# A change to a kernel

A Trainium2 kernel in raw Bass. Each change is traced through the code before it is run; then its result is given, and at the end why.

## The inputs

From the reference program:

~~~python
kernel_name = 'mk_gnn_ffn_d4_gnn_r64_41c606'
~~~

The reference program's inputs, by name, type and shape:

~~~text
x: float32 [128, 512]
src: int32 [2048]
dst: int32 [2048]
edge_weight: float32 [2048]
L0_gnn_emb_1: float32 [512, 128]
L0_gnn_emb_2: float32 [512, 128]
L0_gnn_alpha_p: float32 [1]
L0_gnn_beta_p: float32 [1]
L0_ffn_Wg: float32 [512, 8]
L0_ffn_W1: float32 [8, 512, 1024]
L0_ffn_b1: float32 [8, 1024]
L0_ffn_W2: float32 [8, 1024, 512]
L0_ffn_b2: float32 [8, 512]
L1_gnn_eps: float32 []
L1_gnn_W1: float32 [512, 512]
L1_gnn_b1: float32 [512]
L1_gnn_W2: float32 [512, 512]
L1_gnn_b2: float32 [512]
L1_gnn_gamma: float32 [512]
L1_gnn_beta: float32 [512]
L1_ffn_Wr: float32 [512, 8]
L1_ffn_br: float32 [8]
L1_ffn_W1: float32 [8, 512, 32]
L1_ffn_b1: float32 [8, 32]
L1_ffn_W2: float32 [8, 32, 512]
L1_ffn_b2: float32 [8, 512]
L2_gnn_gate_W: float32 [512, 4]
L2_gnn_gate_b: float32 [4]
L2_gnn_Wl: float32 [4, 2, 512, 512]
L2_gnn_bl: float32 [4, 2, 512]
L2_gnn_Wr: float32 [4, 2, 512, 512]
L2_ffn_rw: float32 [7, 512]
L2_ffn_rb: float32 [7]
L2_ffn_w1: float32 [8, 512, 2048]
L2_ffn_b1: float32 [8, 2048]
L2_ffn_w2: float32 [8, 2048, 512]
L2_ffn_b2: float32 [8, 512]
L3_gnn_Wq: float32 [512, 512]
L3_gnn_Wk: float32 [512, 512]
L3_gnn_Wv: float32 [512, 512]
L3_gnn_Wo: float32 [512, 512]
L3_gnn_ln1_g: float32 [512]
L3_gnn_ln1_b: float32 [512]
L3_gnn_ln2_g: float32 [512]
L3_gnn_ln2_b: float32 [512]
L3_gnn_W1: float32 [512, 32]
L3_gnn_b1: float32 [32]
L3_gnn_W2: float32 [32, 512]
L3_gnn_b2: float32 [512]
L3_ffn_gate_w: float32 [8, 512]
L3_ffn_w1: float32 [8, 1024, 512]
L3_ffn_w2: float32 [8, 512, 1024]
L3_ffn_sg_gate: float32 [1024, 512]
L3_ffn_sg_up: float32 [1024, 512]
L3_ffn_sg_down: float32 [512, 1024]
~~~

## The kernel

This version passes the check below. Parts that the changes do not touch are left out, as marked.

~~~python
from contextlib import ExitStack
import concourse.bass as bass
from concourse import mybir
P = 128
D = 512
KC = D // P
NE = 2048
EC = NE // P
RAW_SLOTS = 8
SPLIT_SLOTS = 4
WIDE_SLOTS = 4
# ... lines 12 to 17 stand in the diff
E8 = 8
E4 = 4
HEADS = 8
DK = D // HEADS
# ... lines 22 to 29 left out
AX_X = mybir.AxisListType.X
G_L0F = 0
G_L1G = G_L0F + 32
G_L2G = G_L1G + 2
G_L2F = G_L2G + 16
G_L3G = G_L2F + 64
G_L3F = G_L3G + 4
CHUNKS = G_L3F + 38
class Pipe:
    def __init__(self, tag, g0, n, per_expert, turned, summed, act, lead=0, biased=None, widened=None, rounded=0, routed=1):
        self.tag, self.g0, self.n, self.U = tag, g0, n, per_expert
        self.turned = turned
        self.summed = summed
        self.act, self.lead = act, lead
        self.biased, self.widened = biased, widened
        self.rounded, self.routed = rounded, routed
    def chunk(self, s):
        if self.lead:
            return self.g0 + 2 * s if s <= self.n else self.g0 + 2 * self.n + (s - self.n)
        if s < 2:
# ... lines 50 to 59 stand in the diff
NORMED = ["l0g", "l0f", "l1g", "l1g_out", "l1f", "l2g", "l2f", "l3g", "l3g_mid", "l3g_out", "l3f"]
LAYERS = [t for t in NORMED if "_" not in t]
PRODUCTS = [t for t in LAYERS if t not in ("l0g", "l1f")]
STAGES = {
# ... lines 64 to 67 left out
    "logits": ["l0f", "l1f", "l2g", "l2f", "l3f"],
    "max": ["l0f", "l2g", "l3f"], "exp": ["l0g", "l0f", "l2g", "l3f"],
    "gates": ["l0f", "l1f", "l2g", "l2f"],
    "gT": ["l0f", "l1f", "l2f"], "gTs": ["l0f", "l1f", "l2f"],
    "seed": ["l0f", "l2f"],
}
def nth(stage, tag):
    return STAGES[stage].index(tag) + 1
# ... lines 76 to 81 left out
def gnn_ffn_kernel(nc, A, out):
    with ExitStack() as ctx:
        def sb(name, shape, dt=F32):
            return ctx.enter_context(nc.sbuf_tensor(name, shape, dt))
# ... lines 86 to 88 left out
        def sm(name):
            if name not in named:
                named[name] = ctx.enter_context(nc.semaphore("s_" + name))
            return named[name]
# ... lines 93 to 95 left out
        X = sb("X", [P, D])
        XN = sb("XN", [P, D])
        XT = sb("XT", [P, KC, P])
# ... lines 99 to 103 left out
        aggT_hi = sb("aggT_hi", [P, 2, KC, P], F32R)
        aggT_lo = sb("aggT_lo", [P, 2, KC, P], F32R)
        bias_hl = sb("bias_hl", [P, D], F32R)
        bias_wide = sb("bias_wide", [P, WIDE_SLOTS, D])
# ... lines 108 to 114 stand in the diff
        iota_t = sb("iota_t", [P, P])
        ident = sb("ident", [P, P])
        c_sd = sb("c_sd", [P, P])
        c_ds = sb("c_ds", [P, P])
# ... lines 119 to 134 left out
        l3b1 = sb("l3b1", [32, 1])
        fT = sb("fT", [33, P])
        scal = sb("scal", [P, 3])
# ... lines 138 to 143 stand in the diff
        rstd = sb("rstd", [P, 2])
        mhalf = sb("mhalf", [P, 1])
# ... lines 146 to 152 stand in the diff
        weight_hot = affine[:].rearrange("p c n -> p (c n)").rearrange("p (k n) -> p k n", n=P)
        diag = agg1
        mat_1 = c_ds
# ... lines 156 to 165 left out
        wt = [bank("wt0"), bank("wt1")]
        ms = bank("ms")
        turned = [tp, wt[0]]
# ... lines 169 to 178 left out
        y_summed = sm("y_summed")
        widened = sm("widened")
        bias_seeded = sm("bias_seeded")
        dve_link = sm("dve_link")
        def wait_rounded(engine, g, quarters=4, it=None):
            engine.wait_ge(w_hi_ready, at(4 * g + quarters, 32, it))
        def wait_split(engine, g, quarters=4, it=None):
            engine.wait_ge(w_lo_ready, at(4 * g + quarters, 32, it))
        def l0_bias_row(e):
            third, p = divmod(e - WIDE_SLOTS // 2, 3)
# ... lines 189 to 191 left out
        def wide_loads(queue, name):
            for s in range(WIDE_SLOTS):
                e, part = divmod(s, 2 if name[:2] == "L0" else 4)
                queue.dma_start(bias_wide[:, s], A[name][e, part * D:(part + 1) * D].partition_broadcast(P)).then_inc(
# ... lines 196 to 198 left out
        def _(sp):
            sp.dma_start(ends_i[:].rearrange("p n k -> p (n k)"), A["edges"]).then_inc(sm("edges_in"), 16)
            sp.dma_start(scal[:], A["scalars"].partition_broadcast(P)).then_inc(sm("scal_in"), 16)
            def small(dst, src, sem):
                sp.dma_start(dst, src).then_inc(sm(sem), 16)
# ... lines 204 to 216 stand in the diff
                if g == RAW_SLOTS:
                    small(wr1[:], A["L1_ffn_Wr"], "routers_in")
                    small(wg2[:], A["L2_gnn_gate_W"], "routers_in")
                    small(rwT[:, 0, :, 0:7], A["L2_ffn_rw"], "routers_in")
                    small(rwT[:, 1], A["L3_ffn_gate_w"], "routers_in")
                    small(rbias[:, 0, :], A["L1_ffn_br"].partition_broadcast(P), "rbias_in")
                    small(rbias[:, 1, 0:E4], A["L2_gnn_gate_b"].partition_broadcast(P), "rbias_in")
                    small(rbias[:, 2, 0:7], A["L2_ffn_rb"].partition_broadcast(P), "rbias_in")
                    for i, name in enumerate(("L1_gnn_b1", "L1_gnn_b2")):
                        small(brow[32 * i:32 * i + 1, :], A[name].rearrange("(a n) -> a n", a=1), "brow_in")
                    small(brow[64:65, 0:E8 * H1], A["L1_ffn_b1"].rearrange("(a e) n -> a (e n)", a=1), "brow_in")
                    small(affine[:, 0], A["L1_gnn_gamma"].partition_broadcast(P), "affine_l1")
                    small(affine[:, 1], A["L1_gnn_beta"].partition_broadcast(P), "affine_l1")
                    small(affine[:, 2:4], A["L1_ffn_W2"], "l1f_w2")
                    small(l3w1[:], A["L3_gnn_W1"], "l3_small_in")
                    small(l3b1[:], A["L3_gnn_b1"].rearrange("(n a) -> n a", a=1), "l3_small_in")
                if g == RAW_SLOTS + 2:
                    sp.wait_ge(sm("l0g_x12"), 1)
                    small(side[:], A["L1_ffn_W1"], "l1f_w1")
            def load(g, it=None):
                if it is None and g <= RAW_SLOTS + 2:
                    early_loads(g)
                if g >= RAW_SLOTS or it is not None:
                    wait_split(sp, g - RAW_SLOTS, 4, it)
                sp.dma_start(raw[:, g % RAW_SLOTS].rearrange("p c n -> p (c n)"),
                             A["chunks"][at(g, RAW_SLOTS, it)]).then_inc(landed[g % RAW_SLOTS], 16)
# ... lines 243 to 249 left out
            sp.wait_ge(sm("x_left"), 3)
            sp.dma_start(out[:, COL_HALVES[0]], X[:, COL_HALVES[0]]).then_inc(sm("out_written"), 16)
            sp.wait_ge(y_summed, L3F.summed + L3F.n // 2)
            sp.dma_start(out[:, COL_HALVES[1]], X[:, COL_HALVES[1]]).then_inc(sm("out_written"), 16)
            sp.wait_ge(sm("out_written"), 32)
        @block.gpsimd
        def _(pool):
            n = [0]
            def link(ins):
                n[0] += 1
                ins.then_inc(sm("pool_link"), 1)
                pool.wait_ge(sm("pool_link"), n[0])
            link(pool.memset(ident[:], 0.0))
            link(pool.affine_select(out=ident[:], in_=ident[:], compare_op=ALU.not_equal, fill=1.0, base=0,
                                    pattern=[[-1, P]], channel_multiplier=1))
# ... lines 265 to 271 stand in the diff
            inv_std("l0g")
            pool.wait_ge(sm("src_ready"), EC)
            link(pool.memset(tri[:], 1.0))
# ... lines 275 to 277 left out
            link(pool.memset(fT[:], 1.0))
            link(pool.memset(half[:], 1.0))
            link(pool.affine_select(out=half[:, 0:1], in_=half[:, 0:1], compare_op=ALU.is_gt, fill=0.0, base=-7,
# ... lines 281 to 286 stand in the diff
                n = pipe.widened + s - WIDE_SLOTS
                if n > 0:
                    pool.wait_ge(widened, n)
                pool.wait_ge(bias_seeded, pipe.biased + s - WIDE_SLOTS + 1)
# ... lines 291 to 296 stand in the diff
                    if pipe is L0F:
                        pool.wait_ge(sm("l0_bias_in"), 16 * (E8 - WIDE_SLOTS // 2))
                    else:
                        pool.wait_ge(sm("l2_bias_in"), 16 * (E8 - WIDE_SLOTS // 4))
                    pool.wait_ge(sm("rstd"), nth("rstd", tag))
                    for s in range(WIDE_SLOTS, pipe.n):
                        widen(pipe, s)
                    pool.wait_ge(widened, pipe.widened + pipe.n - WIDE_SLOTS)
                    link(pool.memset(mhalf[:], -0.5))
        @block.scalar
        def _(act):
            def small(dst, src, sem):
                act.dma_start(dst, src).then_inc(sm(sem), 16)
            small(X[:], A["x"], "x_in")
            small(side[:], A["L0_gnn_emb"], "emb_in")
# ... lines 312 to 338 left out
            def round_turned(ready, bank_ap, dst, done):
                act.wait_ge(sm(ready), 1)
                act.activation(dst, bank_ap[:].rearrange("p (c n) -> p c n", n=P), ACT.Copy).then_inc(sm(done), 1)
            def round_halves(ready, dst, done):
                for part in range(2):
                    act.wait_ge(sm(ready), part + 1)
                    copy_turned(part, dst).then_inc(sm(done), 1)
            def pipeline(pipe, after0):
                def step(s, it=None):
# ... lines 348 to 362 left out
                    if pipe.biased is not None and s + 2 < pipe.n:
                        seed_bias(pipe, s + 2, it)
                    if s == 1 and pipe.routed == 1 and not pipe.lead:
                        after0()
                def activate(s, it=None):
                    act.wait_ge(chunk_done, at(pipe.chunk(s) + 1, 8, it))
                    if pipe.lead == 0:
                        act.activation(h[:, s % 2], pre[s % 2][:], pipe.act).then_inc(h_ready, 1)
                    else:
                        if s == 0:
                            act.wait_ge(sm("rstd"), nth("rstd", pipe.tag))
                        act.activation(h[:, s % 2], pre[s % 2][:], pipe.act, scale=rstd[:, 1:2]).then_inc(
                            sm("gate_ready") if s < pipe.lead else h_ready, 1)
                def high_turned(s, it=None):
                    act.wait_ge(h_turned, at(pipe.turned + s, 4, it))
                    act.activation(hT_hi[:, (s - 1) % 2], tp[:].rearrange("p (c n) -> p c n", n=P),
# ... lines 379 to 385 stand in the diff
                for s in range(4 + 4 * loops, pipe.n + 2):
                    step(s)
            def exp_logits(tag, E):
                act.wait_ge(sm("max"), nth("max", tag))
                act.activation(row[:, 1, 0:E], row[:, 0, 0:E], ACT.Exp, bias=row[:, 7, 0:1],
                               accum_out=row[:, 7, 1:2]).then_inc(sm("exp"), 1)
            def seed_bias(pipe, s, it=None):
                if s >= 2:
                    act.wait_ge(h_ready, at(pipe.turned + s - 1, 4, it))
                if s < WIDE_SLOTS:
                    act.wait_ge(sm("wide_in"), 16 * WIDE_SLOTS * (1 if pipe is L0F else 2))
                else:
                    act.wait_ge(widened, at(pipe.widened + s - WIDE_SLOTS + 1, 4, it))
                act.activation(pre[s % 2][:], bias_wide[:, s % WIDE_SLOTS], ACT.Copy).then_inc(bias_seeded, 1)
# ... lines 400 to 434 left out
            act.wait_ge(bias_seeded, L0F.n)
            wide_loads(act, "L2_ffn_b1")
            act.wait_ge(sm("bias_zero"), 1)
            act.wait_ge(sm("half"), 1)
            act.wait_ge(sm("bl_in"), 32)
            act.activation(bias_hl[0:16, :], l2g_raw, ACT.Copy).then_inc(sm("bias_hi"), 1)
# ... lines 441 to 456 left out
            act.activation(sel_all[:], sel_cols[:].unsqueeze(2).broadcast_to([P, E8, P]), ACT.Copy).then_inc(
                sm("sel_all"), 1)
            act.wait_ge(sm("unlinked"), 1)
            act.activation(pen[:], iota_t[:], ACT.Copy, scale=MASKED)
            act.activation(ident_r[:], ident[:], ACT.Copy).then_inc(sm("ident_r"), 1)
            small_done = sm("l1f_done")
# ... lines 463 to 469 stand in the diff
                act.wait_ge(sm("l2g_agg"), s)
                act.activation(aggT_hi[:, agg_slot(s - 1)], wt[0][:].rearrange("p (c n) -> p c n", n=P),
                               ACT.Copy).then_inc(sm("l2g_agg_hi"), 1)
            g = G_L2G
            for s in range(E4 + 2):
# ... lines 475 to 488 left out
                if s >= 2:
                    round_chunk(g + AHEAD)
                    round_chunk(g + 1 + AHEAD)
                    act.wait_ge(sm("gates"), nth("gates", "l2g"))
                    if s >= 4:
                        act.wait_ge(sm("l2g_summed"), s - 3)
                    if s == E4 + 1:
                        for part, cols in enumerate(COL_HALVES):
# ... lines 497 to 500 left out
                            act.activation(weighted[:, s % 2 * D + cols.start:s % 2 * D + cols.stop],
                                           (y[s % 2], ms)[part][:, 0:D // 2], ACT.Relu, scale=gates[:, s - 2:s - 1]).then_inc(
# ... lines 503 to 505 left out
                    act.activation(weighted[:, (s % 2) * D:(s % 2 + 1) * D], y[s % 2][:], ACT.Relu,
                                   scale=gates[:, s - 2:s - 1]).then_inc(sm("l2g_out"), 1)
# ... lines 508 to 521 left out
            act.wait_ge(widened, L2F.widened + L2F.n - WIDE_SLOTS)
# ... lines 523 to 557 left out
            act.activation(fT[0:32, :], ms[0:32, 0:P], ACT.Relu, bias=l3b1[:, 0:1]).then_inc(sm("l3g_f1s"), 1)
# ... lines 559 to 563 left out
        def _(pe):
            def product(g, dst, xs_hi, xs_lo, start, stop, it=None, seeded=False, low=None, high=None, between=None):
# ... lines 566 to 569 left out
                for i, (xs, ws, k) in enumerate(passes):
# ... lines 571 to 574 left out
                    if i == 2 * KC and low is not None:
                        pe.wait_ge(low[0], low[1])
                    if i == KC and between is not None:
                        between()
                    last = pe.matmul(dst, xs[:, k], ws[:, k], start=start and i == 0,
                                     stop=stop and i == len(passes) - 1, skip_group_check=seeded)
                last.then_inc(chunk_done, 1)
            def product_halves(g, dsts, xs_hi, xs_lo, start, stop, low, first_done=None, high=None):
# ... lines 583 to 586 left out
                for part, cols in enumerate(COL_HALVES):
                    for i, (xs, ws, k) in enumerate(passes):
# ... lines 589 to 592 left out
                        if part == 0 and i == 2 * KC:
                            pe.wait_ge(low[0], low[1])
                        last = pe.matmul(dsts[part][:, 0:D // 2], xs[:, k], ws[:, k, cols], start=start and i == 0,
                                         stop=stop and i == len(passes) - 1)
                    if part == 0 and first_done is not None:
                        last.then_inc(first_done, 1)
                last.then_inc(chunk_done, 1)
            def turn(dst, src, done, n=KC):
                for c in range(n):
                    last = pe.transpose(dst[:, c * P:(c + 1) * P], src[:, c * P:(c + 1) * P], ident[:])
                last.then_inc(done, 1)
            def turn_half(src, part, done):
                for c in range(2):
                    col = (2 * part + c) * P
                    last = pe.transpose(turned[part][:, c * P:(c + 1) * P], src[:, col:col + P], ident[:])
                last.then_inc(done, 1)
            def keep_clock(n):
                for _ in range(n):
                    pe.transpose(wt[1][:, 0:P], ident[:], ident[:])
# ... lines 612 to 616 left out
            def logits(tag, w, E):
                for c in range(KC):
                    if c % 2 == 0:
                        pe.wait_ge(sm("xt32"), half_of("xt32", tag, c // 2))
                    last = pe.matmul(ms[:, 0:E], XT[:, c], w[:, c, 0:E], start=c == 0, stop=c == KC - 1)
                last.then_inc(sm("logits"), 1)
# ... lines 623 to 631 stand in the diff
                    low = None
                    high = None
                    if s == 0:
                        high = (sm("xhi"), half_of("xhi", pipe.tag, 0))
                        low = (sm("xlo"), half_of("xlo", pipe.tag, 1))
                    if s < pipe.lead:
                        product(g, pre[s % 2][:], x_hi, x_lo, True, True, low=low, high=high)
# ... lines 639 to 641 left out
                    elif s < pipe.n:
                        biased = pipe.biased is not None
                        if biased:
                            pe.wait_ge(bias_seeded, at(pipe.biased + s + 1, 4, it))
                        inner = router if s == 0 and pipe is L0F else None
                        product(g, pre[s % 2][:], x_hi, x_lo, not biased, True, it, biased, low, high, inner)
                        g += 1
# ... lines 649 to 655 stand in the diff
                        else:
                            pe.wait_ge(h_ready, at(pipe.turned + s - pipe.lead, 4, it))
                        if pipe.turned + s - 1 > 0:
                            pe.wait_ge(hT_lo_ready, at(pipe.turned + s - 1, 4, it))
                        turn(tp, h[:, (s - 1) % 2], h_turned)
                    if s >= 2:
                        pe.wait_ge(hT_hi_ready, at(pipe.turned + s - 1, 4, it))
                        if s % 2 == 0 and s >= 4:
                            pe.wait_ge(y_summed, at(pipe.summed + (s - 4) // 2, 2, it))
                        if s >= pipe.n:
                            product_halves(g, (y[((s - 2) // 2) % 2], pre[0]), hT_hi[:, s % 2], hT_lo[:, s % 2],
                                           s % 2 == 0, s % 2 == 1, (hT_lo_ready, pipe.turned + s - 1),
                                           sm(pipe.tag + "_left") if s > pipe.n else None)
# ... lines 669 to 684 stand in the diff
                for k in ks:
                    pe.wait_ge(sm("src_ready"), k + 1)
                    pe.wait_ge(sm("weight_ready"), k + 1)
# ... lines 688 to 700 left out
            for i in range(2):
                for c in range(KC):
                    last = pe.matmul(pre[i][:, 0:P], side[:, c, i * P:(i + 1) * P], XT[:, c],
                                     start=c == 0, stop=c == KC - 1)
                last.then_inc(sm("l0g_x12"), 1)
            weighted_edges(range(3, HOTS_AHEAD))
# ... lines 707 to 715 stand in the diff
            pe.transpose(ms[:, 0:P], mat_a[:], ident[:]).then_inc(sm("l0g_aT"), 1)
            counted_edges(range(COUNTS_AHEAD, COUNTS_AHEAD + 2))
            pe.wait_ge(sm("l0g_aTs"), 1)
            pe.matmul(tp[:, 0:P], mat_a[:], mat_b[:], start=True, stop=True).then_inc(sm("l0g_a2"), 1)
            pe.wait_ge(sm("l0g_diag"), 1)
            pe.matmul(wt[1][:, 0:P], mat_b[:], diag[:], start=True, stop=False)
            pe.matmul(wt[1][:, 0:P], ident[:], diag[:], start=False, stop=False)
            pe.wait_ge(sm("l0g_m1"), 1)
            pe.wait_ge(sm("l0g_a2s"), 1)
            pe.matmul(wt[1][:, 0:P], agg2[:], mat_1[:], start=False, stop=True).then_inc(sm("l0g_m3"), 1)
            pe.matmul(y[0][:, 0:P], diag[:], mat_b[:], start=True, stop=False)
            pe.matmul(y[0][:, 0:P], ident[:], diag[:], start=False, stop=False)
# ... lines 728 to 731 left out
            for bank_ap, cols in zip((wt[0], tp), COL_HALVES):
                pe.matmul(bank_ap[:, 0:D // 2], mat_5T[:], XN[:, cols], start=True, stop=True).then_inc(
                    sm("l0g_out"), 1)
            counted_edges(range(COUNTS_AHEAD + 4, EC))
            def graph_matrices(s):
                if s == L0F.n:
                    pe.wait_ge(sm("c_sd"), 1)
                    pe.transpose(ms[:, 0:P], c_sd[:], ident[:]).then_inc(sm("c_dsT"), 1)
            turn_x("l0f")
            pe.wait_ge(sm("wg0_in"), 16)
            pe.wait_ge(sm("b2_l0"), 16)
            pipeline(L0F, lambda: logits("l0f", wg0, E8), True, graph_matrices)
            pe.wait_ge(sm("brow_in"), 48)
            pe.wait_ge(y_summed, L0F.summed + L0F.n // 2 - 1)
            for bank_ap, cols in zip((pre[1], y[0]), COL_HALVES):
                pe.matmul(bank_ap[:, 0:D // 2], ones[32:33, :], brow[32:33, cols], start=True, stop=False)
            pe.wait_ge(y_summed, L0F.summed + L0F.n // 2)
# ... lines 749 to 751 left out
            for part in range(2):
                pe.wait_ge(sm("xn"), half_of("xn", "l1g", part))
                for c in range(2):
                    col = (2 * part + c) * P
                    last = pe.matmul(turned[part][:, c * P:(c + 1) * P], XN[:, col:col + P], agg1[:], start=True,
                                     stop=True)
                last.then_inc(sm("xt"), 1)
# ... lines 759 to 761 left out
            pe.transpose(ms[:, P:2 * P], mat_a[:], ident[:]).then_inc(sm("agg2T"), 1)
# ... lines 763 to 772 left out
            for c in range(KC):
                last = pe.matmul(pre[0][:, 0:256], XT[:, c], side[:, c], start=False, stop=c == KC - 1)
            last.then_inc(sm("l1f_pre"), 1)
# ... lines 776 to 779 left out
            pe.wait_ge(sm("gTs"), nth("gTs", "l1f"))
# ... lines 781 to 784 left out
            for bank_ap, cols in zip(y, COL_HALVES):
                for c in range(2):
                    last = pe.matmul(bank_ap[:, 0:D // 2], h[:, 1, c * P:(c + 1) * P], affine[:, 2 + c, cols], start=False,
                                     stop=c == 1)
                last.then_inc(sm("l1f_y"), 1)
            turn_x("l2g")
            pe.wait_ge(sm("agg2"), 1)
            for c in range(KC):
                last = pe.matmul(y[0][:, c * P:(c + 1) * P], XN[:, c * P:(c + 1) * P], agg2[:], start=True, stop=True)
            last.then_inc(sm("l2g_xagg"), 1)
# ... lines 795 to 797 left out
            for s in range(E4 + 2):
# ... lines 799 to 808 left out
                if 1 <= s <= E4:
# ... lines 810 to 815 left out
                    for c in range(KC):
                        last = pe.matmul(wt[0][:, c * P:(c + 1) * P], hs[:, c * P:(c + 1) * P], agg2[:], start=True,
                                         stop=True)
                    last.then_inc(sm("l2g_agg"), 1)
                if s >= 2:
# ... lines 821 to 835 left out
                    product(g, y[s % 2][:], hT_hi[:, s % 2], hT_lo[:, s % 2], False, False,
                            low=(sm("l2g_h_lo"), s - 1))
                    pe.wait_ge(sm("l2g_agg_hi"), s - 1)
                    product(g + 1, y[s % 2][:], aggT_hi[:, agg_slot(s - 2)], aggT_lo[:, agg_slot(s - 2)], False, True,
                            low=(sm("l2g_agg_lo"), s - 1))
                    g += 2
            turn_x("l2f")
            pe.wait_ge(sm("b2_l2"), 16)
# ... lines 844 to 854 left out
            for part in range(2):
                pe.wait_ge(sm("l3g_k"), part + 1)
                for c in range(2):
                    col = (2 * part + c) * P
                    last = pe.transpose(k_turned[part][:, c * P:(c + 1) * P], h[:, 1, col:col + P], ident[:])
                last.then_inc(sm("l3g_kT"), 1)
            def scores():
                pe.wait_ge(sm("l3g_qTs"), 1)
                for j in range(HEADS // 2):
                    if j % 2 == 0:
                        pe.wait_ge(sm("l3g_kTs"), j // 2 + 1)
                    for p in range(2):
                        rows = slice(p * DK, (p + 1) * DK)
                        last = pe.matmul(scored[p][:, j * P:(j + 1) * P],
# ... lines 869 to 871 left out
                last.then_inc(sm("l3g_scores"), 1)
            product(G_L3G + 2, y[0][:], x_hi, x_lo, True, True, between=scores)
            def turn_exps(p):
                pe.wait_ge(sm("l3g_exp"), p + 1)
                for j in range(HEADS // 2):
                    i = 4 * p + j
                    last = pe.transpose((tp, y[1])[p][:, j * P:(j + 1) * P], scratch[:, i * P:(i + 1) * P], ident[:])
                last.then_inc(sm("l3g_pT"), 1)
            probs_T = side[:].rearrange("p c n -> p (c n)")
            def weigh_values(p):
                pe.wait_ge(sm("l3g_pTs"), p + 1)
                for j in range(HEADS // 2):
                    i, hd = 4 * p + j, 2 * j + p
                    last = pe.matmul(pre[p][:, j * (DK + 1):(j + 1) * (DK + 1)], probs_T[:, i * P:(i + 1) * P],
                                     values[:, hd], start=True, stop=True)
                last.then_inc(sm("l3g_av"), 1)
# ... lines 888 to 905 left out
            for c in range(KC):
                if c % 2 == 0:
                    pe.wait_ge(sm("l3g_midTs"), c // 2 + 1)
                last = pe.matmul(ms[0:32, 0:P], l3w1[:, c], XT[:, c], start=c == 0, stop=c == KC - 1)
# ... lines 910 to 916 stand in the diff
            pe.wait_ge(sm("var"), nth("var", "l3f"))
            turn_x("l3f")
            pipeline(L3F, lambda: logits("l3f", rwT[:, 1], E8), False)
        @block.vector
        def _(dve):
            n = [0]
            def link(ins):
                n[0] += 1
                ins.then_inc(dve_link, 1)
                dve.wait_ge(dve_link, n[0])
            def chunks4(ap):
                return ap[:].rearrange("p (c n) -> p c n", n=P)
            def statistics(tag, src):
                link(dve.bn_stats(st[:], src))
                dve.bn_aggr(mv[:], st[:]).then_inc(sm("var"), 1)
                dve.wait_ge(sm("var"), nth("var", tag))
                dve.tensor_scalar(rstd[:, 0:1], mv[:, 1:2], LN_EPS, None, ALU.add).then_inc(sm("var_eps"), 1)
            def var_of_halves(tag):
                dve.bn_aggr(mv[:], st_halves[:].rearrange("p a b -> p (a b)")).then_inc(sm("var"), 1)
                dve.wait_ge(sm("var"), nth("var", tag))
                dve.tensor_scalar(rstd[:, 0:1], mv[:, 1:2], LN_EPS, None, ALU.add).then_inc(sm("var_eps"), 1)
            def centre_scale(tag, dst, src, gamma):
                dve.wait_ge(sm("var"), nth("var", tag))
# ... lines 940 to 947 left out
            def normalise_x(tag):
                dve.wait_ge(sm("rstd"), nth("rstd", tag))
# ... lines 950 to 952 left out
            def centre_x():
                for cols in COL_HALVES:
                    dve.tensor_scalar(XN[:, cols], X[:, cols], mv[:, 0:1], None, ALU.subtract).then_inc(sm("xn"), 1)
# ... lines 956 to 967 left out
            def low_turned(ready, bank_ap, hi, dst, done):
                dve.wait_ge(sm(ready), 1)
                dve.tensor_tensor(dst, chunks4(bank_ap), hi.bitcast(F32), ALU.subtract).then_inc(sm(done), 1)
            def split_chunk(g, it=None):
# ... lines 972 to 975 left out
                dve.tensor_tensor(w_lo[:, i], raw[:, g % RAW_SLOTS], w_hi[:, i].bitcast(F32),
                                  ALU.subtract).then_inc(w_lo_ready, 4)
            def split_part(g, first, n):
                wait_rounded(dve, g, first + n)
                part = slice(first, first + n)
                dve.tensor_tensor(w_lo[:, g % SPLIT_SLOTS, part], raw[:, g % RAW_SLOTS, part],
                                  w_hi[:, g % SPLIT_SLOTS, part].bitcast(F32), ALU.subtract).then_inc(w_lo_ready, n)
            def top(values, E, k, src, dst):
                one, other = values.unsqueeze(1).broadcast_to([P, E, E]), values.unsqueeze(2).broadcast_to([P, E, E])
                above = cmp[:, 0, 0:E * E].rearrange("p (a b) -> p a b", b=E)
                equal = cmp[:, 1, 0:E * E].rearrange("p (a b) -> p a b", b=E)
                link(dve.tensor_tensor(above, one, other, ALU.is_gt))
                link(dve.tensor_tensor(equal, one, other, ALU.is_equal))
                link(dve.tensor_tensor(equal, equal, tri[:, 0:E, 0:E], ALU.mult))
                link(dve.tensor_tensor(above, above, equal, ALU.add))
                link(dve.reduce_sum(row[:, 6, 0:E], above, AX_X))
                return dve.scalar_tensor_tensor(out=dst, in0=row[:, 6, 0:E], scalar=float(k), in1=src,
                                                op0=ALU.is_lt, op1=ALU.mult)
            def first_largest(values, E, dst):
# ... lines 995 to 997 left out
                link(dve.tensor_tensor(earlier, row[:, 2, 0:E].unsqueeze(1).broadcast_to([P, E, E]), tri[:, 0:E, 0:E],
                                       ALU.mult))
                link(dve.reduce_sum(row[:, 6, 0:E], earlier, AX_X))
                return dve.scalar_tensor_tensor(out=dst, in0=row[:, 6, 0:E], scalar=1.0, in1=row[:, 2, 0:E],
                                                op0=ALU.is_lt, op1=ALU.mult)
            def logits_in(tag, E, bias=None):
                dve.wait_ge(sm("logits"), nth("logits", tag))
                if bias is None:
                    link(dve.tensor_copy(row[:, 0, 0:E], ms[:, 0:E]))
                else:
                    return dve.tensor_tensor(row[:, 0, 0:E], ms[:, 0:E], rbias[:, bias, 0:E], ALU.add)
            def negative_max(tag, E):
                link(dve.reduce_max(row[:, 7, 2:3], row[:, 0, 0:E], AX_X))
                dve.tensor_scalar(row[:, 7, 0:1], row[:, 7, 2:3], -1.0, None, ALU.mult).then_inc(sm("max"), 1)
            def softmax_top(tag, E, k):
# ... lines 1013 to 1019 stand in the diff
            def pipeline(pipe, router, per_gate, seeded, between=None, early=None, following=None):
                def step(s, it=None):
                    g = pipe.chunk(s)
                    if pipe.lead and s == 0:
                        router()
                    if s < pipe.n:
# ... lines 1026 to 1033 stand in the diff
                                          ALU.subtract).then_inc(hT_lo_ready, 1)
                    if s < pipe.lead:
                        dve.wait_ge(sm("gate_ready"), s + 1)
                        dve.wait_ge(chunk_done, pipe.chunk(s) + 2)
                        dve.scalar_tensor_tensor(out=h[:, s % 2], in0=y[s % 2][:], scalar=rstd[:, 1:2], in1=h[:, s % 2],
                                                 op0=ALU.mult, op1=ALU.mult).then_inc(sm("shared_ready"), 1)
                    if s == 1:
                        split_chunk(g + AHEAD) if pipe.lead else router()
                    if s == 0 and early is not None:
                        early()
                    if s % 2 == 0 and s >= 4:
                        add_pair((s - 4) // 2, it)
# ... lines 1046 to 1053 stand in the diff
                    last = pipe.chunk(2 * q + 3) + (1 if 2 * q + 3 < pipe.n else 0)
                    dve.wait_ge(chunk_done, at(last + 1, 8, it))
                    dve.wait_ge(y_summed, at(pipe.summed + q, 2, it)) if pipe.summed + q > 0 else None
                    col = q // per_gate
                    gate = gates[:, col:col + 1] if it is None else gates[:, bass.ds(col + (2 // per_gate) * it, 1)]
                    dve.scalar_tensor_tensor(out=X[:], in0=y[q % 2][:], scalar=gate, in1=X[:], op0=ALU.mult,
                                             op1=ALU.add).then_inc(y_summed, 1)
                def last_pair(q):
                    gate = gates[:, q // per_gate:q // per_gate + 1]
                    dve.wait_ge(y_summed, pipe.summed + q)
                    for part, cols in enumerate(COL_HALVES):
# ... lines 1065 to 1068 left out
                        dve.scalar_tensor_tensor(out=X[:, cols], in0=(y[q % 2], pre[0])[part][:, 0:D // 2], scalar=gate,
                                                 in1=X[:, cols], op0=ALU.mult, op1=ALU.add).then_inc(
                            sm("x_left") if part == 0 else y_summed, 1)
                        if following is not None:
                            dve.wait_ge(sm("x_left"), 1 if pipe is L0F else 2) if part == 0 else dve.wait_ge(
                                y_summed, pipe.summed + q + 1)
# ... lines 1075 to 1086 stand in the diff
            dve.wait_ge(sm("x_in"), 16)
            statistics("l0g", X[:])
            dve.wait_ge(sm("edges_in"), 16)
            dve.tensor_copy(ends[:], ends_i[:, 0:2]).then_inc(sm("ends_ready"), 1)
            dve.wait_ge(sm("ends_ready"), 1)
            dve.wait_ge(sm("consts"), 1)
            def one_hots(dst, n, k, done):
                group = slice(k, k + HOT_GROUP)
                dve.tensor_tensor(dst[:, group], iota_t[:].unsqueeze(1).broadcast_to([P, HOT_GROUP, P]),
                                  ends[:, n, group].unsqueeze(2).broadcast_to([P, HOT_GROUP, P]),
# ... lines 1097 to 1106 left out
            dve.wait_ge(sm("exp"), nth("exp", "l0g"))
# ... lines 1108 to 1118 left out
            dve.scalar_tensor_tensor(out=mat_a[:], in0=mat_a[:], scalar=row[:, 1, 0:1], in1=mat_b[:],
                                     op0=ALU.mult, op1=ALU.add).then_inc(sm("l0g_a"), 1)
            dve.tensor_scalar(diag[:], ident[:], row[:, 1, 1:2], None, ALU.mult).then_inc(sm("l0g_diag"), 1)
            dve.wait_ge(sm("l0g_aT"), 1)
            dve.tensor_copy(mat_b[:], ms[:, 0:P]).then_inc(sm("l0g_aTs"), 1)
            dve.wait_ge(sm("l0g_diag"), 1)
            dve.tensor_tensor(mat_1[:], mat_a[:], diag[:], ALU.add).then_inc(sm("l0g_m1"), 1)
# ... lines 1126 to 1128 left out
            dve.tensor_copy(mat_3[:], wt[1][:, 0:P]).then_inc(sm("l0g_m3s"), 1)
# ... lines 1130 to 1140 left out
            def graph_matrices(s):
                if s == L0F.n + 1:
                    split_part(G_L1G, 0, 1)
                if s == L0F.n:
# ... lines 1145 to 1147 left out
                    dve.scalar_tensor_tensor(out=agg1[:], in0=ident[:], scalar=row[:, 3, 3:4], in1=ms[:, 0:P],
                                             op0=ALU.mult, op1=ALU.add).then_inc(sm("agg1"), 1)
# ... lines 1150 to 1171 left out
            dve.tensor_copy(agg2[:], ms[:, P:2 * P]).then_inc(sm("agg2"), 1)
# ... lines 1173 to 1181 left out
            dve.wait_ge(sm("rstd"), nth("rstd", "l1g_out"))
            link(times_rstd_plus(X[:], XN[:], X[:]))
            layer_norm("l1f")
            dve.tensor_tensor(sel_cols[:], ident[:, 0:E8], ident[:, E8:2 * E8], ALU.add).then_inc(sm("sel_cols"), 1)
# ... lines 1186 to 1188 left out
            first_largest(row[:, 0, 0:E8], E8, gates[:, 0:E8]).then_inc(sm("gates"), 1)
            dve.wait_ge(sm("gates"), nth("gates", "l1f"))
# ... lines 1191 to 1198 left out
            dve.scalar_tensor_tensor(out=hl, in0=hl.bitcast(F32), scalar=half[:, 1:2], in1=l2g_raw, op0=ALU.mult,
                                     op1=ALU.add).then_inc(sm("bl_split"), 1)
            split_part(G_L1G + 2, 2, 2)
            for part, cols in enumerate(COL_HALVES):
                dve.wait_ge(sm("l1f_y"), part + 1)
                dve.tensor_tensor(X[:, cols], X[:, cols], y[part][:, 0:D // 2], ALU.add).then_inc(sm("l1f_done"), 1)
# ... lines 1205 to 1212 left out
            def low_agg(s):
                dve.wait_ge(sm("l2g_agg_hi"), s)
                dve.tensor_tensor(aggT_lo[:, agg_slot(s - 1)], chunks4(wt[0]), aggT_hi[:, agg_slot(s - 1)].bitcast(F32),
                                  ALU.subtract).then_inc(sm("l2g_agg_lo"), 1)
            g = G_L2G
            for s in range(E4 + 2):
# ... lines 1219 to 1226 left out
                if 1 <= s <= E4:
                    dve.wait_ge(sm("l2g_h_hi"), s)
                    dve.tensor_tensor(hT_lo[:, (s - 1) % 2], chunks4(tp), hT_hi[:, (s - 1) % 2].bitcast(F32),
                                      ALU.subtract).then_inc(sm("l2g_h_lo"), 1)
                if s == 3:
                    low_agg(s)
                if s >= 2:
# ... lines 1234 to 1246 left out
                    dve.tensor_tensor(X[:], X[:], weighted[:, (s % 2) * D:(s % 2 + 1) * D], ALU.add).then_inc(
# ... lines 1248 to 1253 left out
            split_part(G_L2F + 1, 0, 2)
            low_x("l2f")
            split_part(G_L2F + 1, 2, 2)
            def leaf_logits():
                logits_in("l2f", 7, 2).then_inc(sm("l2f_tree"), 1)
            def route_tree():
                dve.wait_ge(sm("l2f_p"), 1)
                p, q = row[:, 1, 0:7], row[:, 2, 0:7]
                link(dve.tensor_scalar(q, p, -1.0, 1.0, ALU.mult, ALU.add))
                link(dve.tensor_copy(row[:, 3, 0:1], q[:, 0:1]))
                link(dve.tensor_copy(row[:, 3, 1:2], p[:, 0:1]))
                for width, (a, b) in ((2, (3, 4)), (4, (4, None))):
                    leaf = row[:, a, 0:width]
                    nxt = gates[:, 0:2 * width] if b is None else row[:, b, 0:2 * width]
                    nxt = nxt.rearrange("p (n b) -> p n b", b=2)
# ... lines 1269 to 1275 stand in the diff
                if s == L2F.n + 1:
                    split_part(G_L3G, 0, 1)
            pipeline(L2F, route_tree, 2, True, first_quarter, early=leaf_logits, following="l3g")
            centre_x()
            split_part(G_L3G, 1, 3)
            dve.wait_ge(sm("rstd"), nth("rstd", "l3g"))
# ... lines 1282 to 1292 left out
            for p in range(2):
                hs = slice(4 * p, 4 * p + 4)
                link(dve.reduce_max(row[:, 0, hs], chunks4(scored[p]), AX_X))
                dve.tensor_tensor(S[:, hs], chunks4(scored[p]), row[:, 0, hs].unsqueeze(2).broadcast_to([P, 4, P]),
                                  ALU.subtract).then_inc(sm("l3g_centred"), 1)
# ... lines 1298 to 1327 left out
            dve.wait_ge(sm("rstd"), nth("rstd", "l3g_mid"))
# ... lines 1329 to 1334 left out
            for part, cols in enumerate(COL_HALVES):
                dve.wait_ge(sm("l3g_f2"), part + 1)
# ... lines 1337 to 1340 left out
            dve.wait_ge(sm("rstd"), nth("rstd", "l3g_out"))
# ... lines 1342 to 1349 left out
            def route_l3():
                dve.wait_ge(sm("rstd"), nth("rstd", "l3f"))
                dve.wait_ge(sm("logits"), nth("logits", "l3f"))
                link(dve.tensor_scalar(row[:, 0, 0:E8], ms[:, 0:E8], rstd[:, 1:2], None, ALU.mult))
                negative_max("l3f", E8)
                dve.wait_ge(sm("exp"), nth("exp", "l3f"))
# ... lines 1356 to 1366 left out
def _in_order(ups, downs, lead=0):
# ... lines 1368 to 1420 left out
~~~

## The check

Each version is built for the chip and then run in the instruction-level simulator with its race detector on. The run must end, and the outputs must be finite and agree with the reference within bounds. A version can fail by a data race, a semaphore race, a deadlock, NaN or inf, wrong values, a read of memory that it has not written, or a refusal by the build. The simulator fills memory that was never written with NaN and refuses most reads of bytes that still belong to an earlier tile.

## Change 1, to the kernel above

~~~diff
--- before.py
+++ after.py
@@ -12,6 +12,8 @@
 BRIDGE = {"l0g": 0, "l0f": 11, "l1g": 12, "l1f": 35, "l2g": 20, "l2f": 23, "l3g": 11, "l3f": 3}
 BRIDGE_L3G_OUT = (15, 21)
 HOT_GROUP = 4
+SEED_ROWS = 72
+SEED_AT = 5
 HOTS_AHEAD = 5
 COUNTS_AHEAD = 6
 AHEAD = 2
@@ -50,10 +52,12 @@
             return self.g0 + s
         return self.g0 + 2 * (s - 1) if s <= self.n else self.g0 + 2 * self.n - 1
     def loops(self):
-        return (self.n - 4) // 4
-L0F = Pipe("l0f", G_L0F, 16, 2, 0, 1, ACT.Gelu_apprx_tanh, biased=0, widened=0, rounded=2, routed=0)
-L2F = Pipe("l2f", G_L2F, 32, 4, 16, 1 + 8 + 1, ACT.Gelu, biased=16, widened=16 - WIDE_SLOTS, rounded=2, routed=0)
-L3F = Pipe("l3f", G_L3F, 18, 2, 16 + 32, 1 + 8 + 1 + 16, ACT.Silu, lead=2)
+        return (self.n - 4) // 4 - (0 if self.lead else 1)
+    def first_looped(self):
+        return 4 if self.lead else 8
+L0F = Pipe("l0f", G_L0F, 16, 2, 0, 0, ACT.Gelu_apprx_tanh, biased=0, widened=0, rounded=2, routed=0)
+L2F = Pipe("l2f", G_L2F, 32, 4, 16, 8, ACT.Gelu, biased=16, widened=16 - WIDE_SLOTS, rounded=2, routed=0)
+L3F = Pipe("l3f", G_L3F, 18, 2, 16 + 32, 8 + 16, ACT.Silu, lead=2)
 COL_HALVES = [slice(0, D // 2), slice(D // 2, D)]
 def arrived(g):
     return 16 * (g // RAW_SLOTS + 1)
@@ -108,7 +112,8 @@
         scratch = sb("scratch", [P, 4 * D])
         affine = sb("affine", [P, 4, D])
         side = sb("side", [P, KC, 256])
-        b2 = sb("b2", [33, D])
+        b2 = sb("b2", [SEED_ROWS, D])
+        b2_hl = sb("b2_hl", [SEED_ROWS, D], F32R)
         brow = sb("brow", [65, D])
         ones = sb("ones", [65, P])
         sel_all = sb("sel_all", [P, E8, P], F32R)
@@ -138,6 +143,8 @@
         ab = sb("ab", [P, 2])
         gates = sb("gates", [P, 16])
         gT = sb("gT", [E8, P])
+        gates3 = sb("gates3", [P, 3, 32])
+        gT3 = sb("gT3", [SEED_ROWS, P], F32R)
         row = sb("row", [P, 8, E8])
         st = sb("st", [P, 6])
         mv = sb("mv", [P, 2])
@@ -146,7 +153,7 @@
         half = sb("half", [16, 2])
         warm = sb("warm", [P, 1])
         sel_cols = sb("sel_cols", [P, E8])
-        opener = sb("opener", [1, D], mybir.dt.bfloat16)
+        opener = bias_hl[0:1, 0:D // 2].bitcast(mybir.dt.bfloat16)
         src_hot = raw[:, RAW_SLOTS - 2].rearrange("p c n -> p (c n)").rearrange("p (k n) -> p k n", n=P)
         dst_hot = raw[:, RAW_SLOTS - 1].rearrange("p c n -> p (c n)").rearrange("p (k n) -> p k n", n=P)
         edge_weight = ends_i[:, 2].bitcast(F32)
@@ -204,13 +211,15 @@
             def early_loads(g):
                 if g == 3:
                     wide_loads(sp, "L0_ffn_b1")
+                    sp.wait_ge(sm("b2_zero"), 1)
                     for e in range(WIDE_SLOTS // 2, E8):
                         small(l0_bias_row(e), A["L0_ffn_b1"][e:e + 1, :], "l0_bias_in")
                     for top in (0, E8):
                         small(l2g_raw[top:top + E8, :], A["L2_gnn_bl"].rearrange("e l n -> (e l) n"), "bl_in")
                     small(wg0[:], A["L0_ffn_Wg"], "wg0_in")
                 if g == 5:
-                    small(b2[0:E8, :], A["L0_ffn_b2"], "b2_l0")
+                    for top in (0, 32, 64):
+                        small(b2[top:top + E8, :], A["L0_ffn_b2"], "b2_l0")
                 if g == RAW_SLOTS - 2:
                     sp.wait_ge(sm("weighed"), EC)
                     sp.wait_ge(sm("counted"), EC)
@@ -265,7 +274,15 @@
             link(pool.memset(mhalf[:], -0.5))
             pool.iota(iota_t[:], pattern=[[1, P]], base=0, channel_multiplier=0,
                       allow_small_or_imprecise_dtypes=True).then_inc(sm("consts"), 1)
-            pool.memset(opener[:], 0.0).then_inc(sm("opener"), 1)
+            pool.memset(b2[:], 0.0).then_inc(sm("b2_zero"), 1)
+            pool.memset(gates3[:], 0.0).then_inc(sm("gates3_zero"), 1)
+            def split_b2(loaded):
+                pool.wait_ge(sm(loaded), 48)
+                link(pool.tensor_copy(b2_hl[:], b2[:]))
+                rows = slice(32, 32 + E8)
+                pool.tensor_tensor(b2_hl[rows, :], b2[rows, :], b2_hl[rows, :].bitcast(F32), ALU.subtract).then_inc(
+                    sm("b2_split"), 1)
+                pool.wait_ge(sm("b2_split"), 1 if loaded == "b2_l0" else 2)
             def inv_std(tag):
                 pool.wait_ge(sm("var_eps"), nth("var", tag))
                 pool.tensor_tensor(rstd[:, 1:2], rstd[:, 0:1], mhalf[:], ALU.pow).then_inc(sm("rstd"), 1)
@@ -281,6 +298,7 @@
                                     pattern=[[0, 1]], channel_multiplier=1))
             pool.affine_select(out=half[:, 1:2], in_=half[:, 1:2], compare_op=ALU.is_gt, fill=-1.0, base=8,
                                pattern=[[0, 1]], channel_multiplier=-1).then_inc(sm("half"), 1)
+            split_b2("b2_l0")
             def widen(pipe, s):
                 e, part = divmod(s, pipe.U if pipe.U == 4 else 2)
                 bias_row = l0_bias_row(e) if pipe is L0F else l2_bias_row(e)
@@ -291,6 +309,8 @@
                 pool.partition_broadcast(bias_wide[:, s % WIDE_SLOTS], bias_row[:, part * D:(part + 1) * D],
                                          channels=P).then_inc(widened, 1)
             for tag in NORMED[1:]:
+                if tag == "l2f":
+                    split_b2("b2_l2")
                 inv_std(tag)
                 pipe = {"l0f": L0F, "l2f": L2F}.get(tag)
                 if pipe is not None:
@@ -379,7 +399,7 @@
                                    ACT.Copy).then_inc(hT_hi_ready, 1)
                 for s in range(4):
                     step(s)
-                loops = pipe.loops() - (1 if pipe.biased is not None else 0)
+                loops = (pipe.n - 4) // 4 - (1 if pipe.biased is not None else 0)
                 with act.Fori(0, loops) as it:
                     for s in range(4, 8):
                         step(s, it)
@@ -463,7 +483,8 @@
             act.wait_ge(small_done, 2)
             for e in range(4, E8):
                 small(l2_bias_row(e), A["L2_ffn_b1"][e:e + 1, :], "l2_bias_in")
-            small(b2[0:E8, :], A["L2_ffn_b2"], "b2_l2")
+            for top in (0, 32, 64):
+                small(b2[top:top + E8, :], A["L2_ffn_b2"], "b2_l2")
             round_x("l2g", True)
             round_turned("l2g_xagg", y[0], aggT_hi[:, 0], "l2g_xagghi")
             def round_agg(s):
@@ -623,9 +644,14 @@
             def turn_gates(tag, n):
                 pe.wait_ge(sm("gates"), nth("gates", tag))
                 pe.transpose(ms[0:n, 0:P], gates[:, 0:n], ident[:]).then_inc(sm("gT"), 1)
+            def turn_gates3(tag):
+                pe.wait_ge(sm("gates"), nth("gates", tag))
+                pe.transpose(ms[0:SEED_ROWS, 0:P], gates3[:].rearrange("p a n -> p (a n)")[:, 0:SEED_ROWS],
+                             ident[:]).then_inc(sm("gT"), 1)
             def seed(tag, dst):
                 pe.wait_ge(sm("gTs"), nth("gTs", tag))
-                return pe.matmul(dst, gT[:], b2[0:E8, :], start=True, stop=True)
+                pe.wait_ge(sm("b2_split"), nth("seed", tag))
+                return pe.matmul(dst, gT3[:], b2_hl[:], start=True, stop=True)
             def pipeline(pipe, router, seeded, between=None):
                 def step(s, it=None):
                     g = pipe.chunk(s)
@@ -649,7 +675,7 @@
                     if s == 0 and not pipe.lead and pipe is not L0F:
                         router()
                     if s == 3 and seeded:
-                        turn_gates(pipe.tag, E8)
+                        turn_gates3(pipe.tag)
                     if 1 <= s <= pipe.n:
                         if s - 1 < pipe.lead:
                             pe.wait_ge(sm("shared_ready"), s)
@@ -669,16 +695,17 @@
                         else:
                             product(g, y[((s - 2) // 2) % 2][:], hT_hi[:, s % 2], hT_lo[:, s % 2],
                                     s % 2 == 0, s % 2 == 1, it, low=(hT_lo_ready, at(pipe.turned + s - 1, 4, it)))
-                    if s == 3 and seeded:
+                    if s == SEED_AT and it is None and seeded:
                         seed(pipe.tag, wt[0][:]).then_inc(sm("seed"), 1)
                     if between is not None and it is None:
                         between(s)
-                for s in range(4):
+                first = pipe.first_looped()
+                for s in range(first):
                     step(s)
                 with pe.Fori(0, pipe.loops()) as it:
-                    for s in range(4, 8):
+                    for s in range(first, first + 4):
                         step(s, it)
-                for s in range(4 + 4 * pipe.loops(), pipe.n + 2):
+                for s in range(first + 4 * pipe.loops(), pipe.n + 2):
                     step(s)
             pe.wait_ge(sm("consts"), 1)
             def weighted_edges(ks):
@@ -707,9 +734,9 @@
             pe.wait_ge(sm("l0g_x12s"), 2)
             pe.matmul(ms[:, 0:P], h[:, 0, 0:P], h[:, 0, P:2 * P], start=True, stop=True).then_inc(sm("l0g_sim"), 1)
             weighted_edges(range(HOTS_AHEAD, EC))
-            pe.wait_ge(sm("opener"), 1)
+            pe.wait_ge(sm("bias_zero"), 1)
             for bank_ap in pre:
-                pe.matmul(bank_ap[:], opener[0:1, 0:P], opener[0:1, :], start=True, stop=True).then_inc(
+                pe.matmul(bank_ap[:], opener[:, 0:P], opener[:, :], start=True, stop=True).then_inc(
                     sm("pre_opened"), 1)
             counted_edges(range(COUNTS_AHEAD))
             pe.wait_ge(sm("l0g_a"), 1)
@@ -910,7 +937,7 @@
             last.then_inc(sm("l3g_f1"), 1)
             pe.wait_ge(sm("l3g_f1s"), 1)
             for bank_ap, cols in zip((y[0], pre[0]), COL_HALVES):
-                pe.matmul(bank_ap[:, 0:D // 2], fT[:], b2[:, cols], start=True, stop=True).then_inc(sm("l3g_f2"), 1)
+                pe.matmul(bank_ap[:, 0:D // 2], fT[:], b2[0:33, cols], start=True, stop=True).then_inc(sm("l3g_f2"), 1)
             keep_clock(BRIDGE_L3G_OUT[0])
             pe.wait_ge(sm("var"), nth("var", "l3g_out"))
             keep_clock(BRIDGE_L3G_OUT[1])
@@ -1013,7 +1040,21 @@
                 dve.wait_ge(sm("exp"), nth("exp", tag))
                 link(dve.reciprocal(row[:, 7, 3:4], row[:, 7, 1:2]))
                 link(dve.tensor_scalar(row[:, 2, 0:E], row[:, 1, 0:E], row[:, 7, 3:4], None, ALU.mult))
-                top(row[:, 2, 0:E], E, k, row[:, 2, 0:E], gates[:, 0:E]).then_inc(sm("gates"), 1)
+                if tag == "l0f":
+                    link(top(row[:, 2, 0:E], E, k, row[:, 2, 0:E], gates[:, 0:E]))
+                    thrice(tag)
+                else:
+                    top(row[:, 2, 0:E], E, k, row[:, 2, 0:E], gates[:, 0:E]).then_inc(sm("gates"), 1)
+            def thrice(tag):
+                dve.wait_ge(sm("gates3_zero"), 1)
+                dve.tensor_copy(gates3[:, :, 0:E8], gates[:, 0:E8].unsqueeze(1).broadcast_to([P, 3, E8])).then_inc(
+                    sm("gates"), 1)
+            def split_gates(tag):
+                dve.wait_ge(sm("gT"), nth("gT", tag))
+                link(dve.tensor_copy(gT3[:], ms[0:SEED_ROWS, 0:P]))
+                low = slice(64, 64 + E8)
+                dve.tensor_tensor(gT3[low, :], ms[low, 0:P], gT3[low, :].bitcast(F32), ALU.subtract).then_inc(
+                    sm("gTs"), 1)
             def copy_gates(tag):
                 dve.wait_ge(sm("gT"), nth("gT", tag))
                 dve.tensor_copy(gT[:], ms[0:E8, 0:P]).then_inc(sm("gTs"), 1)
@@ -1026,8 +1067,6 @@
                         if not (pipe.lead and s == 0):
                             split_chunk(g + AHEAD, it)
                         g += 1
-                    if s == 3 and seeded:
-                        copy_gates(pipe.tag)
                     if 1 <= s <= pipe.n:
                         dve.wait_ge(hT_hi_ready, at(pipe.turned + s, 4, it))
                         dve.tensor_tensor(hT_lo[:, (s - 1) % 2], chunks4(tp), hT_hi[:, (s - 1) % 2].bitcast(F32),
@@ -1046,8 +1085,11 @@
                     if s >= 2 and g + AHEAD not in (G_L1G, G_L1G + 1, G_L3G, G_L3G + 1):
                         split_chunk(g + AHEAD, it)
                     if s == 3 and seeded:
+                        split_gates(pipe.tag)
+                    if s == SEED_AT and it is None and seeded:
                         dve.wait_ge(sm("seed"), nth("seed", pipe.tag))
-                        dve.tensor_tensor(X[:], X[:], wt[0][:], ALU.add).then_inc(y_summed, 1)
+                        dve.wait_ge(y_summed, pipe.summed + (SEED_AT - 4) // 2 + 1)
+                        link(dve.tensor_tensor(X[:], X[:], wt[0][:], ALU.add))
                     if between is not None and it is None:
                         between(s)
                 def add_pair(q, it=None):
@@ -1075,12 +1117,13 @@
                             link(dve.bn_stats(st_halves[:, part], X[:, cols]))
                     if following is not None:
                         var_of_halves(following)
-                for s in range(4):
+                first = pipe.first_looped()
+                for s in range(first):
                     step(s)
                 with dve.Fori(0, pipe.loops()) as it:
-                    for s in range(4, 8):
+                    for s in range(first, first + 4):
                         step(s, it)
-                for s in range(4 + 4 * pipe.loops(), pipe.n + 2):
+                for s in range(first + 4 * pipe.loops(), pipe.n + 2):
                     step(s)
                 last_pair((pipe.n - 2) // 2)
             dve.memset(bias_hl[:].bitcast(F32), 0.0).then_inc(sm("bias_zero"), 1)
@@ -1269,7 +1312,8 @@
                     link(dve.tensor_tensor(nxt[:, :, 0], leaf, q[:, width - 1:2 * width - 1], ALU.mult))
                     last = dve.tensor_tensor(nxt[:, :, 1], leaf, p[:, width - 1:2 * width - 1], ALU.mult)
                     if b is None:
-                        last.then_inc(sm("gates"), 1)
+                        link(last)
+                        thrice("l2f")
                     else:
                         link(last)
             def first_quarter(s):
~~~

### Trace

1. The hunks in order.
 - Constants `SEED_ROWS = 72` and `SEED_AT = 5`.
 - `loops()` drops one trip for pipes without lead; `first_looped()` gives 8 (4 with lead); `summed` becomes 0, 8, 24.
 - `b2` grows to 72 rows; new `b2_hl`, `gates3`, `gT3`; `opener` becomes a bf16 view of `bias_hl`.
 - SP waits on `b2_zero` and loads `b2` three times (rows 0, 32, 64).
 - Pool zeroes `b2` and `gates3` and gains `split_b2`, called for l0 and l2.
 - ACT keeps its own loop count and loads `b2` three times for l2.
 - PE gains `turn_gates3`, a 72-row F32R seed into `wt[0]` at step 5, an unroll of 8 steps, and the opener wait on `bias_zero`. The l3g product takes `b2[0:33]`.
 - DVE gains `thrice` and `split_gates`; the seed is added to `X` at step 5 without a `y_summed` increment.

2. Arithmetic of the seed. `gates3` is [P,3,32], so its first 72 flat columns hold gates at 0–7, 32–39 and 64–71, zeros between. After the transpose, `gT3` is the rounded copy, with rows 64–71 replaced by the remainder. `b2_hl` is the rounded `b2`, with rows 32–39 replaced by the remainder. The contraction gives hi·hi + hi·lo + lo·hi. Rows 8–31 and 40–63 are zero on both sides, written by the two memsets. Every one of the 72 rows is written before the read, so neither NaN nor a wrong term enters.

3. Loop trips. L0F: `loops()` = 3−1 = 2, first 8, loops cover 8..15, tail starts at 8+8 = 16 and ends at 17. L2F: 7−1 = 6, covering 8..31, tail 32, 33. L3F: 3 loops from 4, tail 16..19. ACT uses (16−4)//4−1 = 2 from 4 for L0F and 6 for L2F, the old numbers written out. The gate column in the DVE loop: s=8 is q=2, col=1, advancing 2//2 = 1 per trip; pairs 2 and 3 use gate 1, the next trip gate 2. Correct for both pipes.

4. `y_summed` counts. L0F adds pairs q=0..7, the last in `last_pair`: 8 increments. L2F adds 16, so L3F starts at 24; L3F adds 9, and SP waits for 24+9 = 33. All agree. On PE at step 2q+2 the wait is `pipe.summed + q − 1`, meaning pairs 0..q−2 are summed, exactly the last reader of `y[q%2]`. At L0F s=4 this is a wait for 0, which is already true; `y[1]` has no earlier L0F pair in it. At s=6 it is 1, so pair 0 has left `y[0]`. After L0F, PE waits 7 before reusing `y[0]` and `pre[1]` and 8 later; pair 6 is `y[0]`'s last reader. These match.

5. X updates on DVE. s=4 adds pair 0 (increment to `summed+1`). At s=5, `pipe.summed + (SEED_AT - 4) // 2 + 1` = `summed+1`, so the seed add reads X after pair 0 landed, and `link(...)` waits for its own completion. Pair 1 at s=6 therefore reads finished X. The Trainium skill's Vector page warns that the pipeline drain does not make a same-engine read-after-write safe; here each edge has a semaphore.

6. Does step 5 lock? PE s=5 issues its products, the turn, then the seed. The seed needs `gTs`, incremented at the end of DVE step 3, which needs `gT`, issued on PE at the start of s=3. The second-layer product at s=5 needs `hT_lo_ready` for turned+4, given by DVE at s=4. DVE at s=5 first makes its lower half (needing the PE turn at s=5, before the seed), splits ahead, then waits on `seed`. PE needs nothing from DVE after that wait to reach the seed. No cycle.

7. Gates. `top` in l0f is now linked before `thrice`; in `route_tree` both halves are linked. `gates3_zero` comes from Pool before the copy. The `gates` increment stays one per tag. The second `thrice` overwrites `gates3` long after DVE waited on `gT` for l0f. In `split_gates` the first copy is linked, and the second op reads `ms` and `gT3` both from partition 64; only one of its inputs is in PSUM, which the PSUM page allows. PE next writes `ms` only after it waited `gTs` at s=5.

8. Loading `b2`. Pool's memset increments `b2_zero`; SP waits for it at g=3, in front of the g=5 loads, so the zeros cannot land over data. Pool then waits 48 = 3·16. Could Pool block SP? SP's wait for `weighed` and `counted` is at g=6, after the three loads; Pool's memset waits on nothing from SP. It closes.

9. PE still has `pe.wait_ge(sm("b2_l0"), 16)` while three DMAs now add 16 each. Can different increments meet it? The DMA page warns that partial counts say nothing about which bytes landed. Yet Pool waits 48 in `split_b2("b2_l0")` before `inv_std("l0f")`. The `rstd` increment of l0f gates `normalise_x` on DVE, whose output `turn_x("l0f")` transposes ahead of that PE line. `turn_x`'s own wait is left out, but any correct read of that `XN` needs it. So all 48 are ordered before the wait. `b2_l2` likewise has `split_b2("b2_l2")` ahead of `inv_std("l2f")`. Besides, the seed itself waits `b2_split`, so no bytes depend on the 16.

10. Reuse of `b2` and `b2_hl`. ACT reloads `b2` after `l1f_done`, which follows the L0F seed, hence Pool's first read. Pool rewrites `b2_hl` after those loads, hence after PE's first seed finished. The l3g load of `b2` is left out. Pool's second read ends before `rstd` of l2f, and ACT's later line `act.wait_ge(widened, L2F.widened + L2F.n - WIDE_SLOTS)` follows it. Nothing printed shows an earlier load.

11. Pool operands. `b2`, `b2_hl` are SBUF only; `split_b2` links its copy before the remainder, and the row range 32–39 lies in the same core for both. The in-place remainder has the same address pattern on input and output.

12. `opener`. 256 four-byte words seen as bf16 give 512 elements, the free size of a bank. DVE's `memset` of `bias_hl` is its first printed pipeline-independent write and increments `bias_zero`, which PE now waits for. ACT later writes `bias_hl[0:16]` after `bias_seeded` reaches 16, and those seedings depend on `h_ready` and on products that PE issued after the opener matmuls. The write-after-read is ordered.

13. `wt[0]`. `turn_x("l0f")` leaves it before step 0's products use `x_hi`/`x_lo`; the seed writes it at s=5, and DVE reads it behind `seed`. The l1g turn needs X statistics after that read. `keep_clock` writes `wt[1]` only. No bank meeting remains.

14. Space: +2048 +384 +512 −1024 = 1920 B per partition. The total cannot be formed from the printed lines; the aliasing of `opener` offsets part of it.

15. Forecast: the version should pass. The riskiest new access is the seed matmul reading `gT3` and `b2_hl`, closed by `pe.wait_ge(sm("b2_split"), nth("seed", tag))` together with the `gTs` wait. Remaining doubt lies in the unseen space total and in the leftover 16-count waits, which are ordered through `rstd`.

Verdict before the run: it passes the check (chance of passing: 79 in 100).

### Result

The version passed the check.

## Why change 1 passed

A near version failed with a data race:

~~~text
RaceCondition: Serialization hazard (Pool instruction with Q7 core 0 reading SBUF partitions 32-47 then Pool instruction with Q7 core 2 reading SBUF partitions 32-47): the earlier instruction is Pool instruction #21 and engine Pool is only synchronized with Pool instructions through #20 when the current instruction issues; two Q7 cores both reading, or both writing, the same 16 SBUF partitions at the same time can corrupt data and hang the Pool engine (seen on trn2 hardware). Make the Pool engine wait for the earlier instruction's completion before it issues the current one.
Earlier instruction:
[cut]
~~~

From that version to this one:

~~~diff
--- before.py
+++ after.py
@@ -283,4 +283,5 @@
                 pool.tensor_tensor(b2_hl[rows, :], b2[rows, :], b2_hl[rows, :].bitcast(F32), ALU.subtract).then_inc(
                     sm("b2_split"), 1)
+                pool.wait_ge(sm("b2_split"), 1 if loaded == "b2_l0" else 2)
             def inv_std(tag):
                 pool.wait_ge(sm("var_eps"), nth("var", tag))
~~~

The rule comes from the message: two Q7 cores that read, or write, the same 16 SBUF partitions at once can corrupt data and hang the Pool engine, so Pool must wait for the earlier instruction. Cores are counted from an operand's start partition.

In `split_b2` the subtraction works on `rows = slice(32, 32 + E8)`, so core 0 serves those rows. An instruction starting at partition 0 reaches partitions 32-47 through core 2.

Before the subtraction, `link(pool.tensor_copy(b2_hl[:], b2[:]))` makes Pool wait for the full-height copy. After it, `pool.wait_ge(sm("b2_split"), 1 if loaded == "b2_l0" else 2)` makes Pool wait for the subtraction.

The near version lacks only that second wait. Its message has core 0 and then core 2 reading partitions 32-47, with Pool synchronized only through #20, one short of #21. The earlier instruction is likely the subtraction. The later one is likely the `pool.tensor_tensor` in `inv_std`, which starts at partition 0; its `var_eps` wait says nothing of `b2_split`. PE's own `b2_split` wait orders PE, not Pool.

The message reports the hazard seen on trn2; no run of this kernel on a chip is shown.

The trace in hindsight. The forecast was right, but no step closed the riskiest place: the wait after the subtraction is never weighed.

Step 11 is false: "the row range 32–39 lies in the same core for both". The copy reaches rows 32–39 through core 2, the subtraction through core 0.

Step 6 misplaces two instructions, without harm to its conclusion: on PE `turn_gates3` follows the first-layer product of s=3 and is not at the start of the step, and DVE at s=5 runs `split_chunk(g + AHEAD, it)` before its lower half.

Step 3 is false at "Correct for both pipes": col=1 at q=2 fits L2F, whose printed `per_gate` is 2. L0F has 16 second-layer chunks at 2 per expert, so 8 pairs for 8 gates, and q=2 needs gate 2; its call is left out.

Recounted and sound: `y_summed` 8, 24, 33; 1920 B. The pass settles the build-space doubt and, for the simulator, the waits of 16. Steps 9, 10 and 13 leaned partly on left-out lines.

To carry over. When Pool gains a compute instruction whose operands start at a partition other than 0, count its Q7 cores from that start and check for a completion wait both before it and after it, against neighbouring Pool instructions that reach the same 16 partitions through another core.
